# A change to a kernel

A Trainium2 kernel in Tile for eight cores. Each change is traced through the code before it is run; then its result is given, and at the end why.

## The inputs

From the reference program:

~~~python
kernel_name = 'mk_hybrid_d1_jaxref_r8_621e21'
~~~

The reference program's inputs, by name, type and shape, before any split over the cores:

~~~text
L0_attn_a_q: bfloat16 [4, 1024, 128]
L0_attn_a_w_qs: bfloat16 [128, 1024]
L0_attn_a_w_ks: bfloat16 [128, 1024]
L0_attn_a_w_vs: bfloat16 [128, 1024]
L0_attn_a_w_rel_pos_k: bfloat16 [192, 1024]
L0_attn_a_rel_embed_bias: bfloat16 [1, 8, 1, 128]
L0_attn_a_rel_pos_bias: bfloat16 [1, 8, 1, 128]
L0_attn_a_w_out: bfloat16 [1024, 128]
L0_attn_a_b_out: bfloat16 [128]
L0_attn_b_Wq: bfloat16 [128, 128]
L0_attn_b_bq: bfloat16 [128]
L0_attn_b_Wk: bfloat16 [128, 8]
L0_attn_b_bk: bfloat16 [8]
L0_attn_b_Wv: bfloat16 [128, 8]
L0_attn_b_bv: bfloat16 [8]
L0_attn_b_Wo: bfloat16 [128, 128]
L0_attn_b_bo: bfloat16 [128]
L0_ffn_Wg: bfloat16 [8, 128]
L0_ffn_W1: bfloat16 [8, 512, 128]
L0_ffn_b1: bfloat16 [8, 512]
L0_ffn_Wo: bfloat16 [128, 256]
L0_ffn_bo: bfloat16 [128]
~~~

## The kernel

This version passes the check below.

~~~python
import math
import numpy as np
import ml_dtypes
import concourse.bass as bass
from concourse import mybir
BF = mybir.dt.bfloat16
F32 = mybir.dt.float32
U32 = mybir.dt.uint32
I32 = mybir.dt.int32
ALU = mybir.AluOpType
ACTF = mybir.ActivationFunctionType
AX = mybir.AxisListType
CORES = ("core_a", "core_b", "hbm")
UNITS = ((0, 1), (2,), (3,))
UW = 1151
def input_shard_spec():
    return {"L0_attn_a_q": (("core_a", "core_b"), None, None)}
def _features():
    length, n = 1024, 32
    a = np.arange(0, length).astype(np.float64)[:, None]
    half = 2.0 ** np.linspace(3.0, 10.0, n)
    fe = np.exp(-math.log(2.0) / half[None] * a)
    cw = 2.0 ** np.arange(1, n + 1) - 1.0
    fc = (cw[None] > a).astype(np.float64)
    sd = length / (2.0 * n)
    mean = np.linspace(length / n, float(length), n)[None]
    conc = (mean / sd) ** 2
    rate = mean / sd**2
    with np.errstate(divide="ignore"):
        lu = np.where(a > 0, (conc - 1) * np.log(np.maximum(a, 1e-300)), -np.inf) - rate * a
    lnorm = np.vectorize(math.lgamma)(conc) - conc * np.log(rate)
    p = np.exp(lu - lnorm) + 1e-8
    return fe, fc, p / p.max(1, keepdims=True)
def _tables():
    fe, fc, fg = _features()
    v = np.zeros((64, 1024))
    c = np.zeros((96, 64))
    _, _, vt = np.linalg.svd(fe[1:].T, full_matrices=False)
    b = vt[:21]
    s = np.abs(b).max(1, keepdims=True)
    v[0:21, 1:] = b / s
    c[0:32, 0:21] = (fe[1:].T @ b.T) * s[:, 0]
    v[21:30, 1:] = fc[1:, 1:10].T
    c[33:42, 21:30] = np.eye(9)
    v[30, 1:] = 1.0
    c[42:64, 30] = 1.0
    v[31:63, 1:] = fg[1:].T
    c[64:96, 31:63] = np.eye(32)
    v[63, 0] = 1.0
    f0 = np.concatenate([fe[0], fc[0], fg[0]])
    t = np.zeros((128, 2048))
    for col in range(2047):
        d = col - 1023
        if d >= 0:
            t[0:64, col] = v[:, d]
        if d < 0:
            t[64:128, col] = v[:, -d]
    r1 = np.zeros((96, 128))
    r2 = np.zeros((96, 128))
    r1[:, 0:64] = c
    r1[:, 64:128] = c
    r2[:, 0:64] = c
    r2[:, 64:128] = -c
    r1[:, 63] = f0
    r1[:, 127] = f0
    return t, r1, r2
def _bf(a):
    return np.ascontiguousarray(a).astype(ml_dtypes.bfloat16)
class _K:
    pass
def kernel(tc, ins, outs):
    nc = tc.nc
    q_in = ins["L0_attn_a_q"]
    table, r1, r2 = _tables()
    cst = np.zeros((128, 128 + 128 + 128 + 128 + 16 + 8))
    cst[:, 0:128] = np.eye(128)
    cst[0:96, 128:256] = r1
    cst[0:96, 256:384] = r2
    for g in range(4):
        for d in range(8):
            cst[d, 384 + 32 * g + d] = 1.0
    for d in range(8):
        cst[8 + d, 512 + d] = 1.0
    cst[:, 528:536] = np.arange(8)[None]
    tri = (np.arange(128)[:, None] <= np.arange(128)[None]).astype(np.float64)
    masks = np.zeros((2, 128, 2, 128))
    masks[0, :, 0] = tri
    masks[1, :, 0] = 1.0
    masks[1, :, 1] = tri
    cst_d = nc.inline_tensor(_bf(cst), name="cst")
    tab_d = nc.inline_tensor(_bf(table), name="postab")
    msk_d = nc.inline_tensor(_bf(masks), name="masks")
    pid = nc.partition_id()
    par = pid % 2
    bat = pid // 2
    with (
        tc.sbuf_pool(name="wt", bufs=1) as wt,
        tc.sbuf_pool(name="wk", bufs=2) as wk,
        tc.tile_pool(name="dr", bufs=4, space=bass.MemoryType.DRAM) as dr,
    ):
        bal = {"a": 0.0, "d": 0.0}
        phase = {"ps": None, "slots": {}, "turn": {}}
        def psum_phase(name, slots):
            if phase["ps"] is not None:
                phase["cm"].__exit__(None, None, None)
            phase["cm"] = tc.psum_pool(name=name, bufs=1, reuse_waits="tile")
            phase.update(ps=phase["cm"].__enter__(), slots=slots, turn={})
        def pt_(shape, dt, name, tag):
            banks = phase["slots"][tag]
            if isinstance(banks, int):
                return phase["ps"].tile(shape, dt, name=name, tag=tag, bufs=banks)
            k = phase["turn"].get(tag, 0)
            phase["turn"][tag] = k + 1
            b, bufs = banks[k % len(banks)]
            return phase["ps"].tile(shape, dt, name=name, tag=f"bank{b}_{bufs}_{tag == 'hp'}", bufs=bufs, offset=2048 * b)
        psum_phase("ps0", {"s": 8})
        def pick(n):
            ca, cd = n * 0.833 + 60, n * 1.042 + 70
            if bal["a"] + ca <= bal["d"] + cd:
                bal["a"] += ca
                return "a"
            bal["d"] += cd
            return "d"
        def evac(out, in_, scale=None, bias=None, eng=None):
            n = 1
            for s in in_.shape[1:]:
                n *= s
            e = eng or pick(n)
            if e == "a":
                if bias is None and scale is None:
                    nc.scalar.copy(out, in_)
                else:
                    nc.scalar.activation(
                        out, in_, ACTF.Identity, bias=0.0 if bias is None else bias,
                        scale=1.0 if scale is None else scale,
                    )
            else:
                if bias is None and scale is None:
                    nc.vector.tensor_copy(out, in_)
                elif bias is None:
                    nc.vector.tensor_scalar(out, in_, scale, None, ALU.mult)
                elif scale is None:
                    nc.vector.tensor_scalar(out, in_, bias, None, ALU.add)
                else:
                    nc.vector.tensor_scalar(out, in_, scale, bias, ALU.mult, ALU.add)
        x_k = wt.tile([128, 8, 128], BF, name="x_k")
        nc.sync.dma_start(out=x_k[:], in_=q_in[0].rearrange("(j p) d -> p j d", p=128))
        cst_s = wt.tile([128, 536], BF, name="cst_s")
        nc.scalar.dma_start(out=cst_s[:], in_=cst_d[:, :])
        eye = cst_s[:, 0:128]
        wq = wt.tile([128, 1024], BF, name="wq")
        nc.scalar.dma_start(out=wq[:], in_=ins["L0_attn_a_w_qs"][:, :])
        wkk = wt.tile([128, 1024], BF, name="wkk")
        nc.scalar.dma_start(out=wkk[:], in_=ins["L0_attn_a_w_ks"][:, :])
        wr1 = wt.tile([96, 1024], BF, name="wr1")
        nc.sync.dma_start(out=wr1[:], in_=ins["L0_attn_a_w_rel_pos_k"][0:96, :])
        wr2 = wt.tile([96, 1024], BF, name="wr2")
        nc.sync.dma_start(out=wr2[:], in_=ins["L0_attn_a_w_rel_pos_k"][96:192, :])
        rb = wt.tile([16, 128], BF, name="rb")
        nc.scalar.dma_start(out=rb[0:8, :], in_=ins["L0_attn_a_rel_embed_bias"][0, :, 0, :])
        nc.scalar.dma_start(out=rb[8:16, :], in_=ins["L0_attn_a_rel_pos_bias"][0, :, 0, :])
        tab = wt.tile([128, 1919], BF, name="tab")
        nc.sync.dma_start(out=tab[:], in_=tab_d[:, bass.ds(128 - 128 * par, 1919)])
        wv = wt.tile([128, 1024], BF, name="wv")
        nc.sync.dma_start(out=wv[:], in_=ins["L0_attn_a_w_vs"][:, :])
        wout = wt.tile([128, 8, 128], BF, name="wout")
        nc.sync.dma_start(out=wout[:], in_=ins["L0_attn_a_w_out"][:].rearrange("(h v) d -> v h d", v=128))
        w1 = wt.tile([128, 32, 128], BF, name="w1")
        nc.sync.dma_start(out=w1[:], in_=ins["L0_ffn_W1"][:].rearrange("e (p c) d -> (e p) c d", c=32))
        xn1 = wt.tile([128, 8, 129], BF, name="xn1")
        nc.gpsimd.memset(xn1[:, :, 128:129], 1.0)
        ones8 = wt.tile([8, 128], BF, name="ones8")
        nc.gpsimd.memset(ones8[:], 1.0)
        bqp = wt.tile([128, 4], BF, name="bqp")
        nc.gpsimd.memset(bqp[:], 0.0)
        wqp = wt.tile([128, 4, 4, 32], BF, name="wqp")
        nc.gpsimd.memset(wqp[:], 0.0)
        b1 = wt.tile([128, 32], BF, name="b1")
        nc.gpsimd.dma_start(out=b1[:], in_=ins["L0_ffn_b1"][:].rearrange("e (p c) -> (e p) c", c=32))
        wg = wt.tile([8, 128], BF, name="wg")
        nc.gpsimd.dma_start(out=wg[:], in_=ins["L0_ffn_Wg"][:, :])
        wo = wt.tile([128, 256], BF, name="wo")
        nc.gpsimd.dma_start(out=wo[:], in_=ins["L0_ffn_Wo"][:, :])
        bout = wt.tile([128, 128], BF, name="bout")
        nc.gpsimd.dma_start(out=bout[:], in_=ins["L0_attn_a_b_out"][:].unsqueeze(0).to_broadcast([128, 128]))
        bo = wt.tile([128, 128], BF, name="bo")
        nc.gpsimd.dma_start(out=bo[:], in_=ins["L0_ffn_bo"][:].unsqueeze(0).to_broadcast([128, 128]))
        bwq = wt.tile([128, 128], BF, name="bwq")
        nc.gpsimd.dma_start(out=bwq[:], in_=ins["L0_attn_b_Wq"][:, :])
        bwkv = wt.tile([128, 16], BF, name="bwkv")
        bwo = wt.tile([128, 128], BF, name="bwo")
        nc.gpsimd.dma_start(out=bwo[:], in_=ins["L0_attn_b_Wo"][:, :])
        bbo = wt.tile([128, 128], BF, name="bbo")
        nc.gpsimd.dma_start(out=bbo[:], in_=ins["L0_attn_b_bo"][:].unsqueeze(0).to_broadcast([128, 128]))
        bkv = wt.tile([16, 1], BF, name="bkv")
        with nc.allow_non_contiguous_dma(reason="small operands"):
            nc.gpsimd.dma_start(out=bwkv[:, 0:8], in_=ins["L0_attn_b_Wk"][:, :])
            nc.gpsimd.dma_start(out=bwkv[:, 8:16], in_=ins["L0_attn_b_Wv"][:, :])
            bqv = ins["L0_attn_b_bq"][:].rearrange("(t g d) -> g d t", g=4, d=8)
            for g in range(4):
                nc.gpsimd.dma_start(out=bqp[32 * g : 32 * g + 8, :], in_=bqv[g])
            nc.gpsimd.dma_start(out=bkv[0:8, :], in_=ins["L0_attn_b_bk"][:].unsqueeze(1))
            nc.gpsimd.dma_start(out=bkv[8:16, :], in_=ins["L0_attn_b_bv"][:].unsqueeze(1))
        msk = wt.tile([128, 2, 128], BF, name="msk")
        nc.sync.dma_start(out=msk[:], in_=msk_d[bass.ds(par, 1)].squeeze(0))
        iota8 = wt.tile([128, 8], F32, name="iota8")
        nc.gpsimd.tensor_copy(iota8[:], cst_s[:, 528:536])
        nc.gpsimd.tensor_copy(wqp[:, :, :, 0:8], bwq[:].rearrange("p (t g d) -> p t g d", t=4, g=4))
        bq_s = wt.tile([128, 4], F32, name="bq_s")
        isq8 = 1.0 / math.sqrt(8.0)
        nc.gpsimd.tensor_scalar(bq_s[:], bqp[:], isq8, None, ALU.mult)
        bkv_s = wt.tile([16, 1], F32, name="bkv_s")
        nc.gpsimd.tensor_copy(bkv_s[:], bkv[:])
        def after(later, earlier):
            tc.add_manual_dep(
                later.ins, earlier.ins.name,
                mybir.DependencyInfo(mybir.DependencyClass.NoSync, mybir.DependencyReason.DATA),
                reason="accumulation order in a bank",
            )
        def rsqrt_dve(rs, v, n):
            ih = wk.tile([128, 8], I32, name="rq_i")
            a = wk.tile([128, 8], F32, name="rq_a")
            nc.vector.tensor_scalar(ih[:, 0:n], v.bitcast(I32), 1, None, ALU.logical_shift_right)
            nc.vector.tensor_scalar(rs.bitcast(I32), ih[:, 0:n], -1, 0x5F1FFFF9, ALU.mult, ALU.add)
            for c3, c1 in ((-0.703952253, 1.68191391), (-0.5, 1.5)):
                nc.vector.tensor_tensor(a[:, 0:n], rs, rs, ALU.mult)
                nc.vector.scalar_tensor_tensor(a[:, 0:n], a[:, 0:n], c3, v, ALU.mult, ALU.mult)
                nc.vector.scalar_tensor_tensor(rs, a[:, 0:n], c1, rs, ALU.add, ALU.mult)
        def layernorm(xt, n, out, name):
            st = wk.tile([128, 8, 6], F32, name="ln_st")
            mv = wk.tile([128, 8, 2], F32, name="ln_mv")
            rs = wk.tile([128, 8], F32, name="ln_rs")
            ve = wk.tile([128, 8], F32, name="ln_ve")
            for i in range(n):
                nc.vector.bn_stats(st[:, i, :], xt[:, i, :])
            for i in range(n):
                nc.vector.bn_aggr(mv[:, i, :], st[:, i, :])
            nc.vector.tensor_scalar(ve[:, 0:n], mv[:, 0:n, 1], 1e-5, None, ALU.add)
            rsqrt_dve(rs[:, 0:n], ve[:, 0:n], n)
            for i in range(n):
                nc.vector.tensor_scalar(
                    out[:, i, :], xt[:, i, :], mv[:, i, 0:1], rs[:, i : i + 1], ALU.subtract, ALU.mult
                )
        def transpose_to(out, xn, n, bias=None, tag="small", eng="d"):
            for j0 in range(0, n, 4):
                m = min(4, n - j0)
                tp = pt_([128, 512], BF, "tp", tag)
                for j in range(m):
                    nc.tensor.transpose(tp[:, j * 128 : (j + 1) * 128], xn[:, j0 + j, :], eye)
                evac(out[:, j0 * 128 : (j0 + m) * 128], tp[:, 0 : m * 128], bias=bias, eng=eng)
        def wtrans(src, name, tag, eng=None):
            dst = wt.tile([128, 8, 128], BF, name=name)
            tp = pt_([128, 1024], BF, "wtp", tag)
            for h in range(8):
                nc.tensor.transpose(tp[:, h * 128 : (h + 1) * 128], src[:, h * 128 : (h + 1) * 128], eye)
            evac(dst[:].rearrange("p h d -> p (h d)"), tp[:], eng=eng)
            return dst
        wqT = wtrans(wq, "wqT", "s", "a")
        wkT = wtrans(wkk, "wkT", "s", "a")
        tp = pt_([128, 16], BF, "rbp", "s")
        nc.tensor.transpose(tp[:], rb[:], eye[0:16, 0:16])
        rbT = wt.tile([128, 16], BF, name="rbT")
        evac(rbT[:], tp[:], eng="a")
        wpmT = wt.tile([128, 8, 128], BF, name="wpmT")
        for h0 in (0, 4):
            tp = pt_([128, 512], F32, "wpp", "s")
            for h in range(4):
                hs = slice((h0 + h) * 128, (h0 + h + 1) * 128)
                o = tp[:, h * 128 : (h + 1) * 128]
                nc.tensor.matmul(o, wr1[:, hs], cst_s[0:96, 128:256], start=True, stop=False)
                nc.tensor.matmul(o, wr2[:, hs], cst_s[0:96, 256:384], start=False, stop=True)
            evac(wpmT[:, h0 : h0 + 4, :].rearrange("p h d -> p (h d)"), tp[:], eng="a")
        scale = 128.0**-0.5
        amat = wt.tile([128, 8, 128], BF, name="amat")
        bmat = wt.tile([128, 8, 128], BF, name="bmat")
        for dst, rhs in ((amat, wkT), (bmat, wpmT)):
            for h0 in (0, 4):
                tp = pt_([128, 512], F32, "abp", "s")
                for h in range(4):
                    nc.tensor.matmul(
                        tp[:, h * 128 : (h + 1) * 128], wqT[:, h0 + h, :], rhs[:, h0 + h, :], start=True, stop=True
                    )
                evac(dst[:, h0 : h0 + 4, :].rearrange("p h d -> p (h d)"), tp[:], scale=scale, eng="a")
        cbp = pt_([128, 16], F32, "cbp", "s")
        for h in range(8):
            nc.tensor.matmul(cbp[:, h : h + 1], wkT[:, h, :], rbT[:, h : h + 1], start=True, stop=True)
            nc.tensor.matmul(cbp[:, 8 + h : 9 + h], wpmT[:, h, :], rbT[:, 8 + h : 9 + h], start=True, stop=True)
        layernorm(x_k, 8, xn1[:, :, 0:128], "k")
        xkT = wt.tile([128, 1024], BF, name="xkT")
        transpose_to(xkT, xn1[:, :, 0:128], 8, tag="s")
        xoT = wt.tile([128, 4, 128], BF, name="xoT")
        xo_inst = nc.vector.tensor_copy(
            xoT[:], xkT[:].rearrange("d (i two m) -> d two i m", two=2, m=128)[:, bass.ds(par, 1)].squeeze(1)
        )
        cb = wt.tile([128, 16], F32, name="cb")
        nc.vector.tensor_copy(cb[:], cbp[:])
        cbb = wt.tile([128, 8], BF, name="cbb")
        nc.vector.tensor_copy(cbb[:], cbp[:, 0:8])
        smx2 = wt.tile([8, 2], F32, name="smx2")
        for c in range(2):
            sp = pt_([8, 512], F32, "shp", "s")
            nc.tensor.matmul(sp[:], cbb[:], xkT[:, c * 512 : (c + 1) * 512], start=True, stop=True)
            nc.vector.reduce_max(smx2[:, c : c + 1], sp[:], axis=AX.X)
        smax = wt.tile([8, 1], F32, name="smax")
        nc.vector.reduce_max(smax[:], smx2[:], axis=AX.X)
        sdg = wt.tile([8, 8], BF, name="sdg")
        nc.vector.tensor_scalar(sdg[:], eye[0:8, 0:8], smax[:, 0:1], -1.0, ALU.mult, ALU.mult)
        tp = pt_([128, 8], F32, "shb", "s")
        nc.tensor.matmul(tp[:], ones8[:], sdg[:], start=True, stop=True)
        nshift = wt.tile([128, 8], F32, name="nshift")
        nc.vector.tensor_copy(nshift[:], tp[:])
        cmat = wt.tile([128, 8, 128], BF, name="cmat")
        w1T = wt.tile([128, 4096], BF, name="w1T")
        woT = wt.tile([128, 2, 128], BF, name="woT")
        wgT = wt.tile([128, 8], BF, name="wgT")
        def late_weights():
            wvT = wtrans(wv, "wvT", "hp")
            for h0 in (0, 4):
                tp = pt_([128, 512], F32, "abp", "hp")
                for h in range(4):
                    nc.tensor.matmul(
                        tp[:, h * 128 : (h + 1) * 128], wvT[:, h0 + h, :], wout[:, h0 + h, :], start=True, stop=True
                    )
                evac(cmat[:, h0 : h0 + 4, :].rearrange("p h d -> p (h d)"), tp[:])
            yield
            rsum = wk.tile([128, 32], F32, name="rsum", bufs=1)
            beta = wk.tile([128, 32], F32, name="beta", bufs=1)
            w1s = wk.tile([128, 32, 128], BF, name="w1s", bufs=1)
            with tc.issue_after(xo_inst.ins):
                for c in range(4):
                    cs = slice(c * 8, c * 8 + 8)
                    nc.vector.reduce_sum(rsum[:, cs], w1[:, cs, :], axis=AX.X)
            nc.gpsimd.tensor_sub(beta[:], b1[:], rsum[:])
            nc.gpsimd.tensor_scalar(beta[:], beta[:], 1.0 / 128.0, None, ALU.mult)
            for c in range(32):
                nc.gpsimd.tensor_scalar(w1s[:, c, :], w1[:, c, :], beta[:, c : c + 1], 1.0, ALU.add, ALU.mult)
            yield
            for c in range(4):
                yield
                yield
                tp = pt_([128, 1024], BF, "w1p", "hp")
                for k in range(8):
                    nc.tensor.transpose(tp[:, k * 128 : (k + 1) * 128], w1s[:, c * 8 + k, :], eye)
                evac(
                    w1T[:].rearrange("d (ea c p) -> d c ea p", ea=16, p=8)[:, c * 8 : c * 8 + 8],
                    tp[:].rearrange("d (c ea p) -> d c ea p", c=8, p=8),
                )
            wo_perm = wk.tile([128, 2, 16, 8], BF, name="wo_perm", bufs=1)
            nc.gpsimd.tensor_copy(wo_perm[:], wo[:].rearrange("d (p k c) -> d k c p", p=8, k=2))
            tp = pt_([128, 256], BF, "wop", "hp")
            for k in range(2):
                nc.tensor.transpose(tp[:, k * 128 : (k + 1) * 128], wo_perm[:, k].rearrange("d c p -> d (c p)"), eye)
            evac(woT[:].rearrange("p k d -> p (k d)"), tp[:], scale=0.5)
            gs = wk.tile([8, 1], F32, name="gs", bufs=1)
            with tc.issue_after(xo_inst.ins):
                nc.vector.reduce_sum(gs[:], wg[:], axis=AX.X)
            wgs = wk.tile([8, 128], BF, name="wgs", bufs=1)
            nc.vector.tensor_scalar(gs[:], gs[:], 1.0 / 128.0, None, ALU.mult)
            nc.vector.tensor_scalar(wgs[:], wg[:], gs[:, 0:1], None, ALU.subtract)
            tp = pt_([128, 8], BF, "wgp", "hp")
            nc.tensor.transpose(tp[:], wgs[:], eye[0:8, 0:8])
            evac(wgT[:], tp[:])
        xres = [wt.tile([128, len(u), 128], F32, name=f"xres{k}") for k, u in enumerate(UNITS)]
        lall = wt.tile([128, 96], F32, name="lall")
        ones = wt.tile([128, 128], BF, name="ones")
        nc.gpsimd.memset(ones[:], 1.0)
        fronts = {}
        yTs = {}
        def a_front(un, h):
            slots = UNITS[un]
            n = len(slots)
            nq = 128 * n
            xo = xoT[:, slots[0] : slots[0] + n, :].rearrange("d s m -> d (s m)")
            zg = pt_([128, 512], F32, "zg", "u")
            nc.tensor.matmul(zg[:, nq : 2 * nq], bmat[:, h, :], xo, start=True, stop=True)
            nc.tensor.matmul(zg[:, 0:nq], amat[:, h, :], xo, start=True, stop=True)
            zT = wk.tile([128, nq], BF, name=f"zT{n}", bufs=6)
            gT = wk.tile([128, nq], BF, name=f"gT{n}", bufs=4)
            evac(gT[:], zg[:, nq : 2 * nq], bias=cb[:, 8 + h : 9 + h])
            evac(zT[:], zg[:, 0:nq], bias=cb[:, h : h + 1])
            usk = []
            u_sb = {}
            for s, i in enumerate(slots):
                u_sb[s] = wk.tile([128, UW], BF, name="u_sb", bufs=6)
                base = 768 - 256 * i
                for c0, c1 in ((0, 384), (384, 768), (768, UW)):
                    up = pt_([128, 512], F32, "up", "u")
                    nc.tensor.matmul(
                        up[:, 0 : c1 - c0], gT[:, s * 128 : (s + 1) * 128], tab[:, base + c0 : base + c1], start=True, stop=True
                    )
                    evac(u_sb[s][:, c0:c1], up[:, 0 : c1 - c0])
            for s in range(n):
                ud = dr.tile([128, UW], BF, name="ud", bufs=10)
                nc.sync.dma_start(out=ud[:], in_=u_sb[s][:])
                uk = wk.tile([128, 1024], BF, name="uk", bufs=10)
                d = ud[:]
                nc.sync.dma_start(out=uk[:], in_=bass.AP(d.tensor, d.offset + 127, [(UW - 1, 128), (1, 1024)]))
                usk.append(uk)
            fronts[un, h] = (zT, usk)
        def a_back(un, h, safe=False):
            slots = UNITS[un]
            n = len(slots)
            nq = 128 * n
            if h == 0:
                yTs[un] = wk.tile([128, 8, nq], BF, name=f"yT{un}", bufs=1)
            yT = yTs[un]
            zT, usk = fronts.pop((un, h))
            kpt = 4 // n
            neg = []
            if safe:
                for s in range(n):
                    mx2 = wk.tile([128, 2], F32, name="s_mx2")
                    for c in range(2):
                        cs = slice(c * 512, (c + 1) * 512)
                        sq = pt_([128, 512], F32, "s_sq", "hp")
                        nc.tensor.matmul(sq[:], zT[:, s * 128 : (s + 1) * 128], xkT[:, cs], start=True, stop=False)
                        nc.tensor.matmul(sq[:], eye, usk[s][:, cs], start=False, stop=True)
                        nc.vector.reduce_max(mx2[:, c : c + 1], sq[:], axis=AX.X)
                    mx1 = wk.tile([128, 1], F32, name="s_mx1")
                    nc.vector.reduce_max(mx1[:], mx2[:], axis=AX.X)
                    dm = wk.tile([128, 128], BF, name="s_dm", bufs=4)
                    nc.vector.tensor_scalar(dm[:], eye, mx1[:, 0:1], -1.0, ALU.mult, ALU.mult)
                    neg.append(dm)
            y = pt_([128, n, 256], F32, "y", "y")
            nt = 8 // kpt
            for qd in range(nt):
                st = pt_([128, kpt, nq], F32, "st", "st")
                prev = None
                for k in range(kpt):
                    kb = slice((kpt * qd + k) * 128, (kpt * qd + k + 1) * 128)
                    mm = nc.tensor.matmul(st[:, k, :], xkT[:, kb], zT[:], start=(k == 0), stop=False, skip_group_check=True)
                    if prev is not None:
                        after(mm, prev)
                    prev = mm
                for k in range(kpt):
                    kb = slice((kpt * qd + k) * 128, (kpt * qd + k + 1) * 128)
                    for s in range(n):
                        o = st[:, k, s * 128 : (s + 1) * 128]
                        if safe:
                            nc.tensor.matmul(o, ones[:], neg[s][:], start=False, stop=False, skip_group_check=True)
                        nc.tensor.matmul(
                            o, usk[s][:, kb], eye, start=False, stop=(s == n - 1 and k == kpt - 1), skip_group_check=True
                        )
                pt = wk.tile([128, kpt, nq], BF, name="pt", tag="pt", bufs=4)
                nc.scalar.activation(pt[:], st[:], ACTF.Exp, bias=0.0 if safe else nshift[:, h : h + 1])
                bal["a"] += 480
                for k in range(kpt):
                    for s in range(n):
                        nc.tensor.matmul(
                            y[:, s, 0:129], pt[:, k, s * 128 : (s + 1) * 128], xn1[:, kpt * qd + k, :],
                            start=(qd == 0 and k == 0 and s == 0), stop=(qd == nt - 1 and k == kpt - 1),
                            skip_group_check=True,
                        )
            ls = lall[:, slots[0] * 8 + h : slots[0] * 8 + h + 8 * (n - 1) + 1 : 8]
            nc.vector.tensor_copy(ls, y[:, :, 128])
            rl = wk.tile([128, n], F32, name="rl")
            nc.vector.reciprocal(rl[:], ls)
            yn = wk.tile([128, n, 128], BF, name="yn")
            nc.vector.tensor_tensor(yn[:], y[:, :, 0:128], rl[:].unsqueeze(2).to_broadcast([128, n, 128]), ALU.mult)
            bal["d"] += 180 + 200 * n
            tp = pt_([128, nq], BF, "ytp", "u")
            for s in range(n):
                nc.tensor.transpose(tp[:, s * 128 : (s + 1) * 128], yn[:, s, :], eye)
            evac(yT[:, h, :], tp[:])
        def a_end(un):
            n = len(UNITS[un])
            yT = yTs[un]
            op = pt_([128, n, 128], F32, "op", "u")
            for s in range(n):
                for h in range(8):
                    nc.tensor.matmul(
                        op[:, s, :], yT[:, h, s * 128 : (s + 1) * 128], cmat[:, h, :], start=(h == 0), stop=(h == 7)
                    )
            nc.vector.tensor_tensor(xres[un][:], xres[un][:], op[:], ALU.add)
        def attn_a(look, safe=False):
            todo = [(un, h) for un in range(len(UNITS)) for h in range(8)]
            f = 0
            for t, (un, h) in enumerate(todo):
                while f < len(todo) and sum(len(UNITS[u]) for u, _ in todo[t:f]) < look:
                    a_front(*todo[f])
                    f += 1
                a_back(un, h, safe)
                if h == 7:
                    a_end(un)
                yield un, h
        def ffn(un, last):
            xr = xres[un]
            n = len(UNITS[un])
            xn = wk.tile([128, n, 128], BF, name="f_xn")
            layernorm(xr, n, xn[:, :, :], "f")
            bal["d"] += 1500 + 700 * n
            yield
            yield
            xT = wk.tile([128, n * 128], BF, name="f_xT")
            transpose_to(xT, xn[:, :, :], n, bias=1.0)
            yield
            lg = pt_([128, n, 8], F32, "lg", "small")
            for s in range(n):
                nc.tensor.matmul(lg[:, s, :], xT[:, s * 128 : (s + 1) * 128], wgT[:], start=True, stop=True)
            mx = wk.tile([128, n, 8], F32, name="mx")
            mi = wk.tile([128, n, 8], U32, name="mi")
            ee = wk.tile([128, n, 8], F32, name="ee")
            zz = wk.tile([128, n], F32, name="zz")
            lgs = wk.tile([128, n, 8], F32, name="lgs")
            nc.vector.tensor_copy(lgs[:], lg[:])
            for s in range(n):
                nc.vector.max(mx[:, s, :], lgs[:, s, :])
            nmx = wk.tile([128, n], F32, name="nmx")
            nc.vector.tensor_scalar(nmx[:], mx[:, :, 0], -1.0, None, ALU.mult)
            for s in range(n):
                nc.scalar.activation(
                    ee[:, s, :], mx[:, s, :], ACTF.Exp, bias=nmx[:, s : s + 1], accum_out=zz[:, s : s + 1]
                )
                nc.vector.max_index(mi[:, s, :], mx[:, s, :], lgs[:, s, :])
            mif = wk.tile([128, n, 2], F32, name="mif")
            nc.vector.tensor_copy(mif[:], mi[:, :, 0:2])
            sw = wk.tile([128, n], F32, name="sw")
            nc.vector.tensor_tensor(sw[:], ee[:, :, 0], ee[:, :, 1], ALU.add)
            den = wk.tile([128, n], F32, name="den")
            nc.vector.scalar_tensor_tensor(den[:], zz[:], 1e-9, sw[:], ALU.mult, ALU.add)
            cmb = wk.tile([128, n, 8], F32, name="cmb")
            c2 = wk.tile([128, n, 8], F32, name="c2")
            dg = wk.tile([128, n, 8, 128], BF, name="dg")
            for s in range(n):
                nc.vector.tensor_scalar(c2[:, s, :], iota8[:], mif[:, s, 0:1], ee[:, s, 0:1], ALU.is_equal, ALU.mult)
                nc.vector.tensor_scalar(cmb[:, s, :], iota8[:], mif[:, s, 1:2], ee[:, s, 1:2], ALU.is_equal, ALU.mult)
            nc.vector.reciprocal(den[:], den[:])
            nc.vector.tensor_tensor(cmb[:], cmb[:], c2[:], ALU.add)
            wsum = wk.tile([128, n], F32, name="wsum")
            nc.vector.tensor_tensor(wsum[:], sw[:], den[:], ALU.mult)
            for s in range(n):
                for e in range(8):
                    nc.vector.tensor_scalar(
                        dg[:, s, e, :], eye, cmb[:, s, e : e + 1], den[:, s : s + 1], ALU.mult, ALU.mult
                    )
            for s in range(n):
                bw = wk.tile([128, 128], F32, name="bw")
                nc.gpsimd.tensor_scalar(bw[:], bo[:], wsum[:, s : s + 1], 0.0, ALU.mult, ALU.add)
                nc.gpsimd.tensor_tensor(xr[:, s, :], xr[:, s, :], bw[:], ALU.add)
            yield
            if last:
                fin = wk.tile([128, n, 128], BF, name="fin")
            w1v = w1T[:].rearrange("d (e ab c) -> d ab e c", ab=2, c=256)
            bal["d"] += 1500 + 1600 * n
            def up(s, ep):
                ab = [pt_([128, 2, 256], F32, "hh", "half") for _ in range(2)]
                for k in (0, 1):
                    nc.tensor.matmul(
                        ab[k][:], xT[:, s * 128 : (s + 1) * 128], w1v[:, 1 - k, 2 * ep : 2 * ep + 2, :], start=True, stop=True
                    )
                th = wk.tile([128, 2, 256], BF, name="th", bufs=3)
                nc.scalar.activation(th[:], ab[0][:], ACTF.Tanh, scale=0.5)
                gg = wk.tile([128, 2, 256], BF, name="gg", bufs=3)
                nc.vector.scalar_tensor_tensor(gg[:], th[:], 1.0, ab[1][:], ALU.add, ALU.mult)
                bal["d"] += 620
                bal["a"] += 490
                return gg
            gg = up(0, 0)
            for s in range(n):
                gc = pt_([128, 2, 128], F32, "gc", "acc")
                for ep in range(4):
                    yield
                    cur = gg
                    if ep < 3 or s + 1 < n:
                        gg = up(s + (ep + 1) // 4, (ep + 1) % 4)
                    for e in range(2):
                        for c in range(2):
                            nc.tensor.matmul(
                                gc[:, c, :], cur[:, e, c * 128 : (c + 1) * 128], dg[:, s, 2 * ep + e, :],
                                start=(ep == 0 and e == 0 and c == 0), stop=(ep == 3 and e == 1),
                                skip_group_check=True,
                            )
                gcs = wk.tile([128, 2, 128], BF, name="gcs")
                evac(gcs[:], gc[:])
                yield
                outp = pt_([128, 128], F32, "fo", "small")
                for c in range(2):
                    nc.tensor.matmul(outp[:], gcs[:, c, :], woT[:, c, :], start=(c == 0), stop=(c == 1))
                nc.vector.tensor_tensor(fin[:, s, :] if last else xr[:, s, :], xr[:, s, :], outp[:], ALU.add)
            if last:
                gather(un, fin)
            yield
        kT4 = [wt.tile([128, 256], BF, name=f"kT4_{i}") for i in range(4)]
        v1 = [wt.tile([128, 2, 9], BF, name=f"v1_{i}") for i in range(4)]
        for i in range(4):
            nc.gpsimd.memset(v1[i][:], 1.0)
        qTs = {}
        everys = {}
        def b_proj(un):
            slots = UNITS[un]
            n = len(slots)
            nq = 128 * n
            xn = wk.tile([128, n, 128], BF, name="f_xn")
            layernorm(xres[un], n, xn[:, :, :], "b")
            bal["d"] += 1500 + 700 * n
            yield
            yield
            xT = wk.tile([128, nq], BF, name="b_xT")
            transpose_to(xT, xn[:, :, :], n)
            yield
            kp = pt_([16, nq], F32, "kp", "small")
            nc.tensor.matmul(kp[:], bwkv[:], xT[:], start=True, stop=True)
            kv = wk.tile([16, nq], BF, name="kv")
            nc.vector.tensor_scalar(kv[:], kp[:], bkv_s[:, 0:1], None, ALU.add)
            every = wk.tile([16, 8, nq], BF, name="every")
            with tc.collective(replica_groups=[list(range(8))], shared_outs=[every[:]], sems=1) as cc:
                (recv,) = cc.sems
                inc = cc.remote_dma_broadcast_einops(every[:], kv[:], remote_sem=recv, repeat="R p f -> S p R f")
                cc.wait_inc(recv, inc, acquire=[every[:]])
            yield
            qT = wt.tile([128, 4, nq], BF, name=f"qT{un}")
            qTs[un] = qT
            for t in range(4):
                qp = pt_([128, nq], F32, "qp", "small")
                nc.tensor.matmul(qp[:], wqp[:, t].rearrange("p g d -> p (g d)"), xT[:], start=True, stop=True)
                evac(qT[:, t, :], qp[:], scale=isq8, bias=bq_s[:, t : t + 1])
            nc.vector.tensor_tensor(
                xres[un][:], xres[un][:], bbo[:].unsqueeze(1).to_broadcast([128, n, 128]), ALU.add
            )
            everys[un] = every
            yield
        def b_kv(un):
            slots = UNITS[un]
            nq = 128 * len(slots)
            every = everys.pop(un)
            kvT = wk.tile([16, 2 * nq], BF, name="kvT")
            nc.vector.tensor_copy(
                kvT[:].rearrange("c (s p m) -> c p s m", p=2, m=128),
                every[:].rearrange("c (b p) (s m) -> c b p s m", p=2, m=128)[:, bass.ds(bat, 1)].squeeze(1),
            )
            for s, i in enumerate(slots):
                kp2 = pt_([128, 256], F32, "kp2", "small")
                nc.tensor.matmul(kp2[:], cst_s[0:16, 384:512], kvT[:, s * 256 : s * 256 + 256], start=True, stop=True)
                evac(kT4[i][:], kp2[:])
                vp = pt_([128, 2, 8], F32, "vp", "small")
                for k in range(2):
                    c0 = s * 256 + k * 128
                    nc.tensor.matmul(vp[:, k, :], kvT[:, c0 : c0 + 128], cst_s[0:16, 512:520], start=True, stop=True)
                nc.vector.tensor_copy(v1[i][:, :, 0:8], vp[:])
        def b_kv_once(un):
            if un in everys:
                b_kv(un)
        def attn_b(un, safe=False):
            qT = qTs[un]
            for s, i in enumerate(UNITS[un]):
                if safe:
                    b_kv_once(un)
                    neg = b_neg_max(qT, s, i)
                acc = pt_([128, 16, 9], F32, "acc", "acc")
                def scores(j, a):
                    if j >= 2 * UNITS[un][0]:
                        b_kv_once(un)
                    whole = pt_([128, 2, 4, 128], F32, "bst", "hp")
                    st = [whole[:, 0], whole[:, 1]]
                    for g in range(2):
                        r = slice(32 * (2 * a + g), 32 * (2 * a + g) + 8)
                        nc.tensor.matmul(
                            st[g], kT4[j // 2][r, (j % 2) * 128 : (j % 2) * 128 + 128],
                            qT[r, :, s * 128 : (s + 1) * 128], start=True, stop=not safe, skip_group_check=True,
                        )
                    if safe:
                        for g in range(2):
                            nc.tensor.matmul(
                                st[g], ones[:], neg[:, 2 * a + g, :, :], start=False, stop=(j < 2 * i),
                                skip_group_check=True,
                            )
                            if j >= 2 * i:
                                nc.tensor.matmul(
                                    st[g], eye, nmask[:, j - 2 * i, :].unsqueeze(1).to_broadcast([128, 4, 128]),
                                    start=False, stop=True, skip_group_check=True,
                                )
                    pt = wk.tile([128, 2, 4, 128], BF, name="bpt", bufs=4)
                    nc.scalar.activation(pt[:], whole[:], ACTF.Exp)
                    bal["a"] += 910
                    if j >= 2 * i and not safe:
                        nc.vector.tensor_tensor(
                            pt[:], pt[:], msk[:, j - 2 * i, :].unsqueeze(1).unsqueeze(1).to_broadcast([128, 2, 4, 128]),
                            ALU.mult,
                        )
                        bal["d"] += 600
                    return pt
                pairs = [(j, a) for j in range(2 * i + 2) for a in range(2)]
                nxt = scores(*pairs[0])
                for k, (j, a) in enumerate(pairs):
                    yield
                    pt = nxt
                    if k + 1 < len(pairs):
                        nxt = scores(*pairs[k + 1])
                    for g in range(2):
                        for t in range(4):
                            nc.tensor.matmul(
                                acc[:, 4 * t + 2 * a + g, :], pt[:, g, t, :], v1[j // 2][:, j % 2, :],
                                start=(j == 0 and a == 0 and g == 0 and t == 0), stop=(j == 2 * i + 1),
                                skip_group_check=True,
                            )
                nc.vector.tensor_copy(lall[:, 32 + 16 * i : 48 + 16 * i], acc[:, :, 8])
                rl = wk.tile([128, 16], F32, name="brl")
                nc.vector.reciprocal(rl[:], acc[:, :, 8])
                at = wk.tile([128, 16, 8], BF, name="bat")
                nc.vector.tensor_tensor(
                    at[:], acc[:, :, 0:8], rl[:].unsqueeze(2).to_broadcast([128, 16, 8]), ALU.mult
                )
                yield
                tp = pt_([128, 128], BF, "btp", "small")
                nc.tensor.transpose(tp[:], at[:].rearrange("p h d -> p (h d)"), eye)
                aT = wk.tile([128, 128], BF, name="baT")
                evac(aT[:], tp[:])
                yield
                op = pt_([128, 128], F32, "bop", "small")
                nc.tensor.matmul(op[:], aT[:], bwo[:], start=True, stop=True)
                nc.vector.tensor_tensor(xres[un][:, s, :], xres[un][:, s, :], op[:], ALU.add)
                yield
        def gather(un, fin):
            slots = UNITS[un]
            n = len(slots)
            allx = wt.tile([128, 8, 128 * n], BF, name=f"allx{un}")
            f2 = fin[:].rearrange("p s d -> p (s d)")
            with tc.collective(replica_groups=[list(range(8))], shared_outs=[allx[:]], sems=1) as cc:
                (recv,) = cc.sems
                inc = cc.remote_dma_broadcast_einops(allx[:], f2, remote_sem=recv, repeat="R p f -> S p R f")
                cc.wait_inc(recv, inc, acquire=[allx[:]])
            for b in range(4):
                dst = outs[0][b].rearrange("(i two m) d -> i m two d", two=2, m=128)
                for s, i in enumerate(slots):
                    nc.sync.dma_start(out=dst[i], in_=allx[:, 2 * b : 2 * b + 2, s * 128 : (s + 1) * 128])
        def chain(*gens):
            for g in gens:
                yield from g
        def run(g):
            for _ in g:
                pass
        def weave(main, side, per, finish=True):
            acc = 0.0
            for _ in main:
                acc += per
                while acc >= 1.0:
                    next(side, None)
                    acc -= 1.0
            if finish:
                run(side)
        for un, u in enumerate(UNITS):
            n = len(u)
            nc.gpsimd.tensor_tensor(
                xres[un][:],
                x_k[:, 2 * u[0] : 2 * u[0] + 2 * n, :].rearrange("p (s two) d -> p two s d", two=2)[:, bass.ds(par, 1)].squeeze(1),
                bout[:].unsqueeze(1).to_broadcast([128, n, 128]), ALU.add
            )
        def part(g, un):
            for u, h in g:
                yield
                if u == un and h == 7:
                    return
        def urgent(g):
            while True:
                phase.update(slots=URGENT)
                with tc.high_priority(offset=100000):
                    try:
                        next(g)
                    except StopIteration:
                        return
                    finally:
                        phase.update(slots=FILL)
                yield
        MAIN = {
            "u": ((0, 2),), "st": ((2, 2),), "y": ((4, 1),), "hp": ((5, 1),), "half": ((5, 2),), "acc": ((7, 1),),
            "small": ((7, 1),),
        }
        FILL = {"hp": ((5, 1),), "half": ((5, 2),), "acc": ((7, 1),), "small": ((0, 1),)}
        URGENT = {"hp": ((2, 1),), "half": ((2, 2),), "acc": ((4, 1),), "small": ((1, 1),)}
        psum_phase("ps1", MAIN)
        main = attn_a(6)
        weave(part(main, 0), late_weights(), 1.5)
        side = chain(ffn(0, False), b_proj(0), ffn(1, False), b_proj(1), attn_b(0))
        weave(part(main, 1), side, 2.5, False)
        weave(part(main, 2), side, 2.5, False)
        phase.update(slots=FILL)
        fill = chain(side, attn_b(1), ffn(0, True), ffn(1, True))
        with tc.manual_schedule(engines={mybir.EngineType.PE}):
            weave(urgent(chain(ffn(2, False), b_proj(2), attn_b(2))), fill, 1.0)
            run(urgent(ffn(2, True)))
        phase["cm"].__exit__(None, None, None)
~~~

## The check

Each version is built for the chip and then run in the instruction-level simulator with its race detector on. The run must end, and the outputs must be finite and agree with the reference within bounds. A version can fail by a data race, a semaphore race, a deadlock, NaN or inf, wrong values, a read of memory that it has not written, or a refusal by the build. The simulator fills memory that was never written with NaN and refuses most reads of bytes that still belong to an earlier tile. Tile gives a tile its slot at its first write; tiles of one tag take their slots in the order in which the code first writes them, while other ready work may be reordered; a deadlock over slots is found when the kernel is built. The race detector takes semaphore waits and drains, with what follows from them, as order. Queue order serves between TensorE's matmuls and transposes, except in the row-tile case below; on another engine it does not order a compute instruction's write after an earlier compute instruction's read, whatever the distance. It also counts as data races, when nothing orders them, two engines on one PSUM bank and 32-partition quadrant, reads included; two matmuls from different row tiles of one tiling mode into one bank and quadrant; and two Pool instructions in which different Q7 cores both read or both write the same 16 partitions, the cores being counted from each operand's start partition. A wait on an engine's compute instruction covers its earlier compute instructions. Most reads of SBUF or PSUM bytes last written under another tensor's name are refused, padding included.

## Change 1, to the kernel above

~~~diff
--- before.py
+++ after.py
@@ -539,7 +539,8 @@
                 nc.gpsimd.tensor_tensor(xr[:, s, :], xr[:, s, :], bw[:], ALU.add)
             yield
             if last:
-                fin = wk.tile([128, n, 128], BF, name="fin")
+                fin = wk.tile([128, n, 128], BF, name=f"fin{un}", bufs=1)
+                fins[un] = fin
             w1v = w1T[:].rearrange("d (e ab c) -> d ab e c", ab=2, c=256)
             bal["d"] += 1500 + 1600 * n
             def up(s, ep):
@@ -577,14 +578,13 @@
                 for c in range(2):
                     nc.tensor.matmul(outp[:], gcs[:, c, :], woT[:, c, :], start=(c == 0), stop=(c == 1))
                 nc.vector.tensor_tensor(fin[:, s, :] if last else xr[:, s, :], xr[:, s, :], outp[:], ALU.add)
-            if last:
-                gather(un, fin)
             yield
         kT4 = [wt.tile([128, 256], BF, name=f"kT4_{i}") for i in range(4)]
         v1 = [wt.tile([128, 2, 9], BF, name=f"v1_{i}") for i in range(4)]
         for i in range(4):
             nc.gpsimd.memset(v1[i][:], 1.0)
         qTs = {}
+        fins = {}
         everys = {}
         def b_proj(un):
             slots = UNITS[un]
@@ -648,8 +648,7 @@
                     neg = b_neg_max(qT, s, i)
                 acc = pt_([128, 16, 9], F32, "acc", "acc")
                 def scores(j, a):
-                    if j >= 2 * UNITS[un][0]:
-                        b_kv_once(un)
+                    b_kv_once(next(u for u, sl in enumerate(UNITS) if j // 2 in sl))
                     whole = pt_([128, 2, 4, 128], F32, "bst", "hp")
                     st = [whole[:, 0], whole[:, 1]]
                     for g in range(2):
@@ -710,8 +709,9 @@
                 nc.tensor.matmul(op[:], aT[:], bwo[:], start=True, stop=True)
                 nc.vector.tensor_tensor(xres[un][:, s, :], xres[un][:, s, :], op[:], ALU.add)
                 yield
-        def gather(un, fin):
+        def gather(un):
             slots = UNITS[un]
+            fin = fins[un]
             n = len(slots)
             allx = wt.tile([128, 8, 128 * n], BF, name=f"allx{un}")
             f2 = fin[:].rearrange("p s d -> p (s d)")
@@ -723,6 +723,7 @@
                 dst = outs[0][b].rearrange("(i two m) d -> i m two d", two=2, m=128)
                 for s, i in enumerate(slots):
                     nc.sync.dma_start(out=dst[i], in_=allx[:, 2 * b : 2 * b + 2, s * 128 : (s + 1) * 128])
+            yield
         def chain(*gens):
             for g in gens:
                 yield from g
@@ -770,12 +771,15 @@
         psum_phase("ps1", MAIN)
         main = attn_a(6)
         weave(part(main, 0), late_weights(), 1.5)
-        side = chain(ffn(0, False), b_proj(0), ffn(1, False), b_proj(1), attn_b(0))
-        weave(part(main, 1), side, 2.5, False)
-        weave(part(main, 2), side, 2.5, False)
+        fill = chain(
+            ffn(0, False), b_proj(0), attn_b(0), ffn(1, False), b_proj(1), ffn(0, True), attn_b(1), gather(0),
+            ffn(1, True), gather(1),
+        )
+        weave(part(main, 1), fill, 2.5, False)
+        weave(part(main, 2), fill, 3.0, False)
         phase.update(slots=FILL)
-        fill = chain(side, attn_b(1), ffn(0, True), ffn(1, True))
         with tc.manual_schedule(engines={mybir.EngineType.PE}):
-            weave(urgent(chain(ffn(2, False), b_proj(2), attn_b(2))), fill, 1.0)
-            run(urgent(ffn(2, True)))
+            weave(urgent(chain(ffn(2, False), b_proj(2), attn_b(2))), fill, 1.2, False)
+            weave(urgent(ffn(2, True)), fill, 1.5)
+            run(urgent(gather(2)))
         phase["cm"].__exit__(None, None, None)
~~~

### Trace

1. The diff, in order.
 - `fin` in `ffn`: tag `fin{un}`, `bufs=1`, stored in `fins[un]`.
 - `ffn` no longer calls `gather`; `fins = {}` is new.
 - `scores` calls `b_kv_once` for the unit that holds slot `j // 2`.
 - `gather(un)` becomes a generator that reads `fins[un]` and ends in `yield`.
 - The drive: one `fill` chain in a new order, rates 2.5 and 3.0 under MAIN, then 1.2 and 1.5 against the urgent chain, then `urgent(gather(2))`. This touches PSUM banks 0 to 7, and `wk` tags shared by fill and urgent.

2. `fin`. Before: two slots of the largest size, 2 x 2 x 128 x 2 B = 1024 B per partition. After: 512 + 256 + 256 = 1024 B, so no growth. Names act as tags elsewhere (`xres{k}`, `kT4_{i}` all stay live in a `bufs=1` pool), so the three tiles are separate. `fins` is bound before any generator runs. All slices `fin[:, s, :]` are written by the vector add before `ffn` ends.

3. Yields per generator. `ffn` with n=2: 4 + 2 x 5 + 1 = 15; n=1: 10. `b_proj`: 5. `attn_b` gives 2(2i+2) + 3 per slot: 7, 11, 15, 19. The cumulative ends in `fill` are ffn(0) 15, b_proj(0) 20, attn_b(0) 38, ffn(1) 48, b_proj(1) 53, ffn(0,True) 68, attn_b(1) 83, gather(0) 84, ffn(1,True) 94, gather(1) 95. Each `part` yields 8 times, so MAIN takes 8 x 2.5 + 8 x 3 = 44 steps and stops inside ffn(1), at the yield for `ep` = 1.

4. Does ffn(1) read `xres[1]` before `a_end(1)`? It starts at step 39, and part 1 accounts for only steps 1 to 20. `a_end(1)` is issued before the last yield of part 1. The read comes later in code order, and Tile puts waits on it.

5. MAIN places `acc` and `small` in one slot: `"acc": ((7, 1),)`, `"small": ((7, 1),)`. Can `b_kv` ask for `kp2` while `acc` is open, and so lock up? attn_b(0) runs wholly under MAIN. Its first `scores(0, 0)` has `j // 2` = 0, unit 0, and calls `b_kv(0)`; `kp2` and `vp` are written and evacuated there. `acc` takes its slot only at its first matmul, after `scores(*pairs[1])`. For slot 1, `un in everys` is false, so nothing is requested. `btp` and `bop` follow the last reads of `acc`. The bank is free each time.

6. attn_b(1) would be the dangerous one: its call for j=4 falls after `acc` is open. It starts at step 69, beyond 44, so it runs under FILL, where `small` is bank 0 and `acc` bank 7. No cycle.

7. Is `kT4[2]` written before urgent attn_b(2) reads it? `b_kv_once` does nothing silently when `everys` lacks the unit. Urgent spends 10 + 5 steps on ffn(2) and b_proj(2); iteration 16 issues pair 0 and iteration 24 issues pair 8, (4, 0). Before that, fill has had floor(23 x 1.2) = 27 steps, total 71. `everys[1] = every` is executed at step 53. So urgent itself runs `b_kv(1)`, under URGENT, with `small` in bank 1 and `acc` in bank 4. Fill reaches its own j=4 at step 69 + 8 = 77, later, and finds the entry popped and the tiles written. The old condition would not have called unit 1 here; the new lookup is what supplies it. At j=6, iteration 28, `b_kv(2)` finds `everys[2]` from iteration 15.

8. `every` has two slots. The code order of first writes is unit 0, unit 1 (step 52), unit 2 (iteration 14, with fill at 44 + 15 = 59). Unit 2 needs unit 0 released, and `b_kv(0)` was issued at step 21. The unit 1 reader comes at iteration 24 and is not needed by that slot. All eight cores run one program, so the collectives meet in the same order.

9. Fill's ffn(1) now overlaps urgent ffn(2), and ffn(1,True) overlaps ffn(2,True). Does any tag need more slots than it has, with PE in code order? `f_xT`, `dg`, `f_xn`, `gcs`: one live tile for each chain, two slots. `gg`: the suspended chain holds one, and the running one holds `cur` and the new one, so 3 against `bufs=3`. `th` dies in its own `up`. `bpt`: 1 + 2 against 4. Third tiles, such as `dg` of ffn(0,True) at step 57, come after ffn(1) ended at 48 and after urgent ffn(2,False) ended at fill step 56. The counts fit.

10. PSUM under the overlap: FILL uses 5-6, 7 and 0; URGENT uses 2-3, 4 and 1. `phase.update(slots=FILL)` in `finally` restores the map before fill runs. `gc` of ffn(1), open in bank 7 at the switch, keeps that slot; its `outp` then takes bank 0. No bank is shared between the chains. The Trainium skill's PSUM page warns that row tiles must not meet in one bank; `scores` gives each `g` its own 2 KiB bank, and the next `a` takes the `hp` slot only after the Exp has read it.

11. Results. ffn(0,True), from step 54, follows attn_b(0), ended at 38, so `xres[0]` is complete. Slots 0 and 1 use only j up to 3, so unit 0's keys suffice. gather(0) at 84 follows ffn(0,True). The first urgent weave has 34 iterations, 40 fill steps, reaching 84. The second offers 15 for the 11 left, and `run(side)` finishes any rest. gather(2) follows ffn(2,True). All three units reach `outs`.

12. Weighing. The riskiest new access is urgent's read of `kT4[2]` and `v1[2]`; it closes with `b_kv_once(next(u for u, sl in enumerate(UNITS) if j // 2 in sl))` and step 53 preceding 71. The next risk is a slot cycle in bank 7, avoided because MAIN ends at step 44. The `gg` count is exact but sufficient. The forecast is a pass, with some doubt left for the scheduler under the new overlap.

Verdict before the run: it passes the check (chance of passing: 83 in 100).

### Result

The version passed the check.

## Why change 1 passed

A near version read memory that it had not written, or went out of bounds:

~~~text
concourse.bass_interp.WorkerFailure: Worker process crashed during simulation: 1 (exit code 1), 2 (exit code 1), 3 (exit code 1), 4 (exit code 1), 5 (exit code 1), 6 (exit code 1), 7 (exit code 1), 8 (exit code 1)
Worker 1 raised RuntimeError: Attempt to read data for sbuf tensor kT4_2_353 (id: 66) accessed memory that's uninitialized
(The other workers' errors are in this exception's `raised`, and on stderr.)
~~~

From that version to this one:

~~~diff
--- before.py
+++ after.py
@@ -649,6 +649,5 @@
                 acc = pt_([128, 16, 9], F32, "acc", "acc")
                 def scores(j, a):
-                    if j >= 2 * UNITS[un][0]:
-                        b_kv_once(un)
+                    b_kv_once(next(u for u, sl in enumerate(UNITS) if j // 2 in sl))
                     whole = pt_([128, 2, 4, 128], F32, "bst", "hp")
                     st = [whole[:, 0], whole[:, 1]]
~~~

The most fragile place is urgent `attn_b(2)` reading `kT4[2]`, which only `b_kv(1)` writes. Pair (4, 0) is issued at urgent iteration 24. By then fill has advanced 27 steps from 44, to 71. Fill's own `attn_b(1)` starts at step 69 and reaches j=4 at step 77, so the read comes first in code order.

The line that keeps it right is `b_kv_once(next(u for u, sl in enumerate(UNITS) if j // 2 in sl))`. For j=4 it picks unit 1. `everys[1]` was set at step 53, so urgent issues `b_kv(1)` before its own matmul.

The near version differs only in `if j >= 2 * UNITS[un][0]:`, which for unit 2 means j >= 6. Nothing wrote `kT4[2]` before the read, and its message names `kT4_2_353` as "uninitialized".

The original kernel had that condition too, but its schedule protected it. There fill stood at 40 + 23 = 63, and `attn_b(1)` issued `b_kv(1)` at step 62.

The deciding rule comes from the code and the message: a tile's writer must be issued before its first reader. The dependency tracking cannot wait for a write that comes later in the code.

The trace in hindsight. The forecast was right, and step 7 decided it: iteration 24, fill at 71, fill's own j=4 at 77, entry available from 53. The near version's message confirms that exact tile.

One number is false. Step 9 says urgent `ffn(2,False)` "ended at fill step 56". The double 1.2 lies slightly below 1.2, so ten additions release 11 fill steps and the figure is 55. The `dg` write at step 57 still follows, so the conclusion stands. The other counts (95 fill steps, 44 under MAIN, 34 urgent iterations, 84) recount correctly.

The pass settles the doubt in step 12 about slots under the new overlap, for the build and the simulator; a chip run is not run.

To carry over. When interleaved generators are reordered or their rates changed, count for each lazily written tile which generator issues its writer before the earliest reader, and check that the lazy call is keyed to the tile being read and not to the unit being processed.
